# Per-layer semaphore container and sizing of the shared scratch buffer in a two-layer graph network kernel

A Trainium2 kernel in raw Bass, reviewed for correctness before it was run.

## The reference

~~~python
import numpy as np
import jax
import jax.numpy as jnp
def _softmax(x, axis=-1):
    return jax.nn.softmax(x, axis=axis)
def _gelu(x):
    return jax.nn.gelu(x, approximate=True)
def _silu(x):
    return jax.nn.silu(x)
def _sigmoid(x):
    return jax.nn.sigmoid(x)
def _layernorm(x, axis=-1, eps=1e-05):
    m = jnp.mean(x, axis=axis, keepdims=True)
    v = jnp.var(x, axis=axis, keepdims=True)
    return (x - m) / jnp.sqrt(v + eps)
def _scatter_add(tgt, idx, src, axis=0):
    return tgt.at[idx].add(src)
def _segment_sum(src, seg, n):
    return jax.ops.segment_sum(src, seg, n)
kernel_name = 'mk_gnn_resnorm_d2_gnn_r8_b892a2'
def setup_inputs(seed: int=0):
    np.random.seed(seed)
    _w = jnp.asarray
    def _rec_inputs():
        import jax
        import jax.numpy as jnp
        _gk = jax.random.key(seed)
        x = -0.0005121 + 1.001 * jax.random.normal(jax.random.fold_in(_gk, 1), (12500, 32), jnp.float32)
        src = jax.random.randint(jax.random.fold_in(_gk, 2), (200000,), 0, 12500, jnp.int32)
        dst = jnp.minimum((12500 * jax.random.uniform(jax.random.fold_in(_gk, 3), (200000,)) ** 2.0).astype(jnp.int32), 99999)
        _o = jnp.argsort(dst, stable=True)
        src = src[_o]
        dst = dst[_o]
        edge_attr_3 = 0.000844983 + 0.999762 * jax.random.normal(jax.random.fold_in(_gk, 11), (200000, 3), jnp.float32)
        edge_attr_32 = 0.000216709 + 1.00012 * jax.random.normal(jax.random.fold_in(_gk, 12), (200000, 32), jnp.float32)
        edge_attr_4 = 0.000714719 + 1.00021 * jax.random.normal(jax.random.fold_in(_gk, 13), (200000, 4), jnp.float32)
        edge_weight = jax.random.uniform(jax.random.fold_in(_gk, 15), (200000,), jnp.float32, 0.0, 1)
        return (x, src, dst, edge_attr_3, edge_attr_32, edge_attr_4, edge_weight)
    x, src, dst, edge_attr_3, edge_attr_32, edge_attr_4, edge_weight = _rec_inputs()
    def _L0_gnn_setup():
        import jax, jax.numpy as jnp
        import numpy as np
        MUL = 8
        N_NODES = 12500
        N_EDGES = 100000
        EDGE_DIM = 32
        MLP_DIM = 64
        W_NUMEL = 4 * MUL * MUL
        ALPHA = 0.25
        C110 = 1.0 / np.sqrt(3.0)
        SI_SCALE = 1.0 / np.sqrt(MUL)
        key = jax.random.key(seed)
        ks = jax.random.split(key, 10)
        node_attr = jax.random.normal(ks[0], (N_NODES, 4 * MUL), dtype=jnp.float32)
        edge_index = jax.random.randint(ks[1], (2, N_EDGES), 0, N_NODES, dtype=jnp.int64)
        edge_sh = jax.random.normal(ks[2], (N_EDGES, 4), dtype=jnp.float32)
        edge_feat = jax.random.normal(ks[3], (N_EDGES, EDGE_DIM), dtype=jnp.float32)
        W1 = jax.random.normal(ks[4], (EDGE_DIM, MLP_DIM), dtype=jnp.float32) / np.sqrt(EDGE_DIM)
        b1 = jnp.zeros((MLP_DIM,), dtype=jnp.float32)
        W2 = jax.random.normal(ks[5], (MLP_DIM, W_NUMEL), dtype=jnp.float32) / np.sqrt(MLP_DIM)
        b2 = jnp.zeros((W_NUMEL,), dtype=jnp.float32)
        si_w0 = jax.random.normal(ks[6], (MUL, MUL), dtype=jnp.float32)
        si_w1 = jax.random.normal(ks[7], (MUL, MUL), dtype=jnp.float32)
        return {'node_attr': node_attr, 'edge_index': edge_index, 'edge_sh': edge_sh, 'edge_feat': edge_feat, 'W1': W1, 'b1': b1, 'W2': W2, 'b2': b2, 'si_w0': si_w0, 'si_w1': si_w1}
    _L0_gnn_all = _L0_gnn_setup()
    _L0_gnn_in = {k: v for k, v in _L0_gnn_all.items() if k in ('W1', 'b1', 'W2', 'b2', 'si_w0', 'si_w1')}
    del _L0_gnn_all
    def _L1_gnn_setup():
        import jax, jax.numpy as jnp
        import numpy as np
        from math import factorial, pi, sqrt
        MUL = 8
        RS = [(MUL, 0), (MUL, 1)]
        N_NODES = 2500
        N_EDGES = 80000
        FEAT_DIM = sum((m * (2 * l + 1) for m, l in RS))
        R_DIM = sum((mo * mi * (2 * min(lo, li) + 1) for mo, lo in RS for mi, li in RS))
        HIDDEN = 64
        def _cg(j1, j2, j3, m1, m2, m3):
            if m1 + m2 != m3:
                return 0.0
            f = factorial
            pre = sqrt((2 * j3 + 1) * f(j3 + j1 - j2) * f(j3 - j1 + j2) * f(j1 + j2 - j3) / f(j1 + j2 + j3 + 1))
            pre *= sqrt(f(j3 + m3) * f(j3 - m3) * f(j1 - m1) * f(j1 + m1) * f(j2 - m2) * f(j2 + m2))
            kmin = max(0, j2 - j3 - m1, j1 - j3 + m2)
            kmax = min(j1 + j2 - j3, j1 - m1, j2 + m2)
            s = 0.0
            for k in range(kmin, kmax + 1):
                s += (-1) ** k / (f(k) * f(j1 + j2 - j3 - k) * f(j1 - m1 - k) * f(j2 + m2 - k) * f(j3 - j2 + m1 + k) * f(j3 - j1 - m2 + k))
            return pre * s
        def _w3j_complex(l1, l2, l3):
            w = np.zeros((2 * l1 + 1, 2 * l2 + 1, 2 * l3 + 1))
            for m1 in range(-l1, l1 + 1):
                for m2 in range(-l2, l2 + 1):
                    m3 = -(m1 + m2)
                    if abs(m3) <= l3:
                        w[m1 + l1, m2 + l2, m3 + l3] = (-1) ** (l1 - l2 - m3) / sqrt(2 * l3 + 1) * _cg(l1, l2, l3, m1, m2, -m3)
            return w
        def _A(l):
            A = np.zeros((2 * l + 1, 2 * l + 1), dtype=complex)
            A[l, l] = 1.0
            for m in range(1, l + 1):
                A[l + m, l + m] = (-1) ** m / sqrt(2)
                A[l + m, l - m] = 1.0 / sqrt(2)
                A[l - m, l - m] = 1j / sqrt(2)
                A[l - m, l + m] = -1j * (-1) ** m / sqrt(2)
            return A
        def real_w3j(l1, l2, l3):
            wc = _w3j_complex(l1, l2, l3).astype(complex)
            wr = np.einsum('abc,ma,nb,oc->mno', wc, _A(l1).conj(), _A(l2).conj(), _A(l3).conj())
            i = int(np.argmax(np.abs(wr)))
            ph = wr.flat[i] / abs(wr.flat[i])
            wr = wr / ph
            assert np.abs(wr.imag).max() < 1e-10
            return np.real(wr).astype(np.float32)
        _W3J = {}
        for _mo, _lo in RS:
            for _mi, _li in RS:
                for _lf in range(abs(_lo - _li), _lo + _li + 1):
                    if (_lo, _lf, _li) not in _W3J:
                        _W3J[_lo, _lf, _li] = jnp.asarray(real_w3j(_lo, _lf, _li))
        _NORM = []
        for _mo, _lo in RS:
            _num = sum((mi * (2 * min(_lo, li) + 1) for mi, li in RS))
            _NORM.append(sqrt(4.0 * pi) * sqrt(2.0 * _lo + 1.0) / sqrt(_num))
        _F_OFFS = [0] + list(np.cumsum([mi * (2 * li + 1) for mi, li in RS]))
        def spherical_harmonics(rel_vec):
            r = rel_vec / jnp.linalg.norm(rel_vec, axis=-1, keepdims=True)
            x, y, z = (r[:, 0], r[:, 1], r[:, 2])
            y0 = jnp.full_like(x, 0.5 / sqrt(pi))[:, None]
            c1 = sqrt(3.0 / (4.0 * pi))
            y1 = c1 * jnp.stack([y, z, x], axis=-1)
            c2a = 0.5 * sqrt(15.0 / pi)
            c2b = 0.25 * sqrt(5.0 / pi)
            c2c = 0.25 * sqrt(15.0 / pi)
            y2 = jnp.stack([c2a * x * y, c2a * y * z, c2b * (3.0 * z * z - 1.0), c2a * x * z, c2c * (x * x - y * y)], axis=-1)
            return jnp.concatenate([y0, y1, y2], axis=-1)
        key = jax.random.key(seed)
        ks = jax.random.split(key, 6)
        features = jax.random.normal(ks[0], (N_NODES, FEAT_DIM), dtype=jnp.float32)
        abs_distances = jax.random.uniform(ks[1], (N_EDGES,), dtype=jnp.float32, minval=0.1, maxval=1.0)
        rel_vec = jax.random.normal(ks[2], (N_EDGES, 3), dtype=jnp.float32)
        edge_index = jax.random.randint(ks[3], (2, N_EDGES), 0, N_NODES, dtype=jnp.int32)
        w1 = jax.random.normal(ks[4], (1, HIDDEN), dtype=jnp.float32)
        b1 = jnp.zeros((HIDDEN,), jnp.float32)
        w2 = jax.random.normal(ks[5], (HIDDEN, R_DIM), dtype=jnp.float32) / sqrt(HIDDEN)
        b2 = jnp.zeros((R_DIM,), jnp.float32)
        return {'features': features, 'abs_distances': abs_distances, 'rel_vec': rel_vec, 'edge_index': edge_index, 'w1': w1, 'b1': b1, 'w2': w2, 'b2': b2}
    _L1_gnn_all = _L1_gnn_setup()
    _L1_gnn_in = {k: v for k, v in _L1_gnn_all.items() if k in ('w1', 'b1', 'w2', 'b2')}
    del _L1_gnn_all
    return {'x': x, 'src': src, 'dst': dst, 'edge_attr_3': edge_attr_3, 'edge_attr_32': edge_attr_32, 'edge_attr_4': edge_attr_4, 'edge_weight': edge_weight, 'L0_gnn_W1': _L0_gnn_in['W1'], 'L0_gnn_b1': _L0_gnn_in['b1'], 'L0_gnn_W2': _L0_gnn_in['W2'], 'L0_gnn_b2': _L0_gnn_in['b2'], 'L0_gnn_si_w0': _L0_gnn_in['si_w0'], 'L0_gnn_si_w1': _L0_gnn_in['si_w1'], 'L1_gnn_w1': _L1_gnn_in['w1'], 'L1_gnn_b1': _L1_gnn_in['b1'], 'L1_gnn_w2': _L1_gnn_in['w2'], 'L1_gnn_b2': _L1_gnn_in['b2']}
def reference(x, src, dst, edge_attr_3, edge_attr_32, edge_attr_4, edge_weight, L0_gnn_W1, L0_gnn_b1, L0_gnn_W2, L0_gnn_b2, L0_gnn_si_w0, L0_gnn_si_w1, L1_gnn_w1, L1_gnn_b1, L1_gnn_w2, L1_gnn_b2):
    import jax
    import jax.numpy as jnp
    def _L0_gnn_ref(node_attr, edge_index, edge_sh, edge_feat, W1, b1, W2, b2, si_w0, si_w1):
        import jax, jax.numpy as jnp
        import numpy as np
        MUL = 8
        N_NODES = 12500
        N_EDGES = 100000
        EDGE_DIM = 32
        MLP_DIM = 64
        W_NUMEL = 4 * MUL * MUL
        ALPHA = 0.25
        C110 = 1.0 / np.sqrt(3.0)
        SI_SCALE = 1.0 / np.sqrt(MUL)
        n = node_attr.shape[0]
        e = edge_sh.shape[0]
        h = jax.nn.relu(edge_feat @ W1 + b1)
        w = (h @ W2 + b2).reshape(e, 4, MUL, MUL)
        w_000, w_011, w_101, w_110 = (w[:, 0], w[:, 1], w[:, 2], w[:, 3])
        s = node_attr[:, :MUL]
        v = node_attr[:, MUL:].reshape(n, MUL, 3)
        src, dst = (edge_index[0], edge_index[1])
        s_e = s[src]
        v_e = v[src]
        sh0 = edge_sh[:, 0]
        sh1 = edge_sh[:, 1:4]
        m0 = ALPHA * (jnp.einsum('ei,eio->eo', s_e * sh0[:, None], w_000) + C110 * jnp.einsum('eim,em,eio->eo', v_e, sh1, w_110))
        m1 = ALPHA * (jnp.einsum('ei,em,eio->eom', s_e, sh1, w_011) + jnp.einsum('eim,eio->eom', v_e * sh0[:, None, None], w_101))
        out0 = jax.ops.segment_sum(m0, dst, num_segments=n)
        out1 = jax.ops.segment_sum(m1.reshape(e, MUL * 3), dst, num_segments=n).reshape(n, MUL, 3)
        out0 = out0 + SI_SCALE * (s @ si_w0)
        out1 = out1 + SI_SCALE * jnp.einsum('nim,io->nom', v, si_w1)
        return jnp.concatenate([out0, out1.reshape(n, MUL * 3)], axis=-1)
    def _L1_gnn_ref(features, abs_distances, rel_vec, edge_index, w1, b1, w2, b2):
        import jax, jax.numpy as jnp
        import numpy as np
        from math import factorial, pi, sqrt
        MUL = 8
        RS = [(MUL, 0), (MUL, 1)]
        N_NODES = 2500
        N_EDGES = 80000
        FEAT_DIM = sum((m * (2 * l + 1) for m, l in RS))
        R_DIM = sum((mo * mi * (2 * min(lo, li) + 1) for mo, lo in RS for mi, li in RS))
        HIDDEN = 64
        def _cg(j1, j2, j3, m1, m2, m3):
            if m1 + m2 != m3:
                return 0.0
            f = factorial
            pre = sqrt((2 * j3 + 1) * f(j3 + j1 - j2) * f(j3 - j1 + j2) * f(j1 + j2 - j3) / f(j1 + j2 + j3 + 1))
            pre *= sqrt(f(j3 + m3) * f(j3 - m3) * f(j1 - m1) * f(j1 + m1) * f(j2 - m2) * f(j2 + m2))
            kmin = max(0, j2 - j3 - m1, j1 - j3 + m2)
            kmax = min(j1 + j2 - j3, j1 - m1, j2 + m2)
            s = 0.0
            for k in range(kmin, kmax + 1):
                s += (-1) ** k / (f(k) * f(j1 + j2 - j3 - k) * f(j1 - m1 - k) * f(j2 + m2 - k) * f(j3 - j2 + m1 + k) * f(j3 - j1 - m2 + k))
            return pre * s
        def _w3j_complex(l1, l2, l3):
            w = np.zeros((2 * l1 + 1, 2 * l2 + 1, 2 * l3 + 1))
            for m1 in range(-l1, l1 + 1):
                for m2 in range(-l2, l2 + 1):
                    m3 = -(m1 + m2)
                    if abs(m3) <= l3:
                        w[m1 + l1, m2 + l2, m3 + l3] = (-1) ** (l1 - l2 - m3) / sqrt(2 * l3 + 1) * _cg(l1, l2, l3, m1, m2, -m3)
            return w
        def _A(l):
            A = np.zeros((2 * l + 1, 2 * l + 1), dtype=complex)
            A[l, l] = 1.0
            for m in range(1, l + 1):
                A[l + m, l + m] = (-1) ** m / sqrt(2)
                A[l + m, l - m] = 1.0 / sqrt(2)
                A[l - m, l - m] = 1j / sqrt(2)
                A[l - m, l + m] = -1j * (-1) ** m / sqrt(2)
            return A
        def real_w3j(l1, l2, l3):
            wc = _w3j_complex(l1, l2, l3).astype(complex)
            wr = np.einsum('abc,ma,nb,oc->mno', wc, _A(l1).conj(), _A(l2).conj(), _A(l3).conj())
            i = int(np.argmax(np.abs(wr)))
            ph = wr.flat[i] / abs(wr.flat[i])
            wr = wr / ph
            assert np.abs(wr.imag).max() < 1e-10
            return np.real(wr).astype(np.float32)
        _W3J = {}
        for _mo, _lo in RS:
            for _mi, _li in RS:
                for _lf in range(abs(_lo - _li), _lo + _li + 1):
                    if (_lo, _lf, _li) not in _W3J:
                        _W3J[_lo, _lf, _li] = jnp.asarray(real_w3j(_lo, _lf, _li))
        _NORM = []
        for _mo, _lo in RS:
            _num = sum((mi * (2 * min(_lo, li) + 1) for mi, li in RS))
            _NORM.append(sqrt(4.0 * pi) * sqrt(2.0 * _lo + 1.0) / sqrt(_num))
        _F_OFFS = [0] + list(np.cumsum([mi * (2 * li + 1) for mi, li in RS]))
        def spherical_harmonics(rel_vec):
            r = rel_vec / jnp.linalg.norm(rel_vec, axis=-1, keepdims=True)
            x, y, z = (r[:, 0], r[:, 1], r[:, 2])
            y0 = jnp.full_like(x, 0.5 / sqrt(pi))[:, None]
            c1 = sqrt(3.0 / (4.0 * pi))
            y1 = c1 * jnp.stack([y, z, x], axis=-1)
            c2a = 0.5 * sqrt(15.0 / pi)
            c2b = 0.25 * sqrt(5.0 / pi)
            c2c = 0.25 * sqrt(15.0 / pi)
            y2 = jnp.stack([c2a * x * y, c2a * y * z, c2b * (3.0 * z * z - 1.0), c2a * x * z, c2c * (x * x - y * y)], axis=-1)
            return jnp.concatenate([y0, y1, y2], axis=-1)
        src, dst = (edge_index[0], edge_index[1])
        R = jax.nn.relu(abs_distances[:, None] @ w1 + b1) @ w2 + b2
        Y = spherical_harmonics(rel_vec)
        Fj = features[src]
        E = Fj.shape[0]
        msg_blocks = []
        r_off = 0
        for i, (mo, lo) in enumerate(RS):
            acc = jnp.zeros((E, mo, 2 * lo + 1), dtype=features.dtype)
            for j, (mi, li) in enumerate(RS):
                n_lf = 2 * min(lo, li) + 1
                sz = mo * mi * n_lf
                Rb = R[:, r_off:r_off + sz].reshape(E, mo, mi, n_lf)
                r_off += sz
                Fb = Fj[:, _F_OFFS[j]:_F_OFFS[j + 1]].reshape(E, mi, 2 * li + 1)
                for k, lf in enumerate(range(abs(lo - li), lo + li + 1)):
                    C = _W3J[lo, lf, li]
                    Yf = Y[:, lf * lf:(lf + 1) * (lf + 1)]
                    acc = acc + _NORM[i] * jnp.einsum('euv,ef,evi,ofi->euo', Rb[..., k], Yf, Fb, C)
            msg_blocks.append(acc.reshape(E, -1))
        msg = jnp.concatenate(msg_blocks, axis=-1)
        out = jnp.zeros((features.shape[0], msg.shape[1]), dtype=features.dtype)
        out = out.at[dst].add(msg)
        return out
    edge_index = jnp.stack([src, dst])
    x = _layernorm(x + _L0_gnn_ref(x, edge_index, edge_attr_4, edge_attr_32, L0_gnn_W1, L0_gnn_b1, L0_gnn_W2, L0_gnn_b2, L0_gnn_si_w0, L0_gnn_si_w1), axis=-1)
    x = _layernorm(x + _L1_gnn_ref(x, edge_weight, edge_attr_3, edge_index, L1_gnn_w1, L1_gnn_b1, L1_gnn_w2, L1_gnn_b2), axis=-1)
    return x
_drawn_inputs = setup_inputs
def setup_inputs(seed=0):
    import zlib
    import numpy as np
    out = dict(_drawn_inputs(seed))
    spreads = {'L0_gnn_b1': (0.0, 0.1),
     'L0_gnn_b2': (0.0, 0.1),
     'L1_gnn_b1': (0.0, 0.1),
     'L1_gnn_b2': (0.0, 0.1)}
    factors = {}
    for name, (base, spread) in spreads.items():
        noise = np.random.default_rng([zlib.crc32(name.encode()), seed]).standard_normal(out[name].shape)
        drawn = base * np.exp(spread * noise) if base else spread * noise
        out[name] = jnp.asarray(drawn.astype(out[name].dtype))
    for name, factor in factors.items():
        out[name] = (out[name] * factor).astype(out[name].dtype)
    return out
~~~

## The kernel before

This version passed the check below.

Parts that the change does not touch are left out, as marked.

~~~python
from contextlib import ExitStack
from math import pi, sqrt
from types import SimpleNamespace
import numpy as np
import concourse.bass as bass
from concourse import mybir
F32, BF16, I32 = mybir.dt.float32, mybir.dt.bfloat16, mybir.dt.int32
ALU = mybir.AluOpType
ACT = mybir.ActivationFunctionType
AX_X = mybir.AxisListType.X
P = 128
N_NODES, N_EDGES = 12500, 200000
MUL, FEAT = 8, 32
HID = 64
TILES = 8
CHUNK = TILES * P
RING = 4
CHUNKS = -(-N_EDGES // (CHUNK * RING)) * RING
ROUNDS = CHUNKS // RING
EDGES = CHUNKS * CHUNK
GROUP_TILES = 4
GROUPS = TILES // GROUP_TILES
N_GROUPS = CHUNKS * GROUPS
GROUP = GROUP_TILES * P
DST_ROWS = EDGES // (4 * GROUP)
BLOCKS = -(-N_NODES // P)
WINDOW = 2
PASSES_ALL = BLOCKS // WINDOW
SELF_CHUNKS = -(-BLOCKS // 4)
AHEAD = 1
MLP_USES = (ROUNDS + AHEAD, *[ROUNDS] * (RING - 1))
LN_EPS = 1e-5
W_COLS = (4 * MUL * MUL, 6 * MUL * MUL)
PROD_COLS = (6 * MUL * MUL, 10 * MUL * MUL)
SUM_COLS = (6 * MUL, 5 * MUL)
HALF_TILES = (4, 2)
HALVES = tuple(TILES // h for h in HALF_TILES)
HALVES_READY = tuple(CHUNKS * h + 2 for h in HALVES)
SCATTERS = (CHUNKS + 1) * GROUPS
ALPHA, C110, SI_SCALE = 0.25, 1.0 / sqrt(3.0), 1.0 / sqrt(MUL)
NORM0 = sqrt(4 * pi) / sqrt(2 * MUL)
NORM1 = sqrt(4 * pi) * sqrt(3.0) / sqrt(4 * MUL)
Y0, Y1 = 0.5 / sqrt(pi), sqrt(3.0 / (4 * pi))
K_00 = NORM0 * Y0
K_01 = NORM0 * Y1 / sqrt(3.0)
K_10 = NORM1 * Y1 / sqrt(3.0)
K_11_0 = NORM1 * Y0 / sqrt(3.0)
K_11_1 = NORM1 * Y1 / sqrt(6.0)
K_11_2 = NORM1 * sqrt(3.0 / (8 * pi))
class Steps:
    def __init__(self, eng, sem, base=0):
        self.eng, self.sem, self.base, self.n = eng, sem, base, 0
    def done(self, instruction):
        instruction.then_inc(self.sem, 1)
        self.n += 1
        return self.n
    def need(self, n):
        self.eng.wait_ge(self.sem, self.base + n)
def build(nc, x, x_nodes, x_self, src, dst, dst_rows, sh, feat, rel, dist, w1_0, b1_0, w2_0, si, w1_1, b1_1, w2_1,
          out):
    x1 = nc.dram_tensor("x1_rows", [BLOCKS * P, FEAT], F32).ap()
    y_dram = nc.dram_tensor("unit_vectors", [P, CHUNKS * TILES * 5], F32).ap()
    off_dram = nc.dram_tensor("window_offsets", [N_GROUPS], I32).ap()
    lo_dram = nc.dram_tensor("window_starts", [N_GROUPS], F32).ap()
    with ExitStack() as ctx:
        def sb(name, shape, dt=F32):
            return ctx.enter_context(nc.sbuf_tensor(name, shape, dt))
        def psum(name, shape, dt=F32):
            return ctx.enter_context(nc.psum_tensor(name, shape, dt))
        def sem(name):
            return ctx.enter_context(nc.semaphore(name))
        table = sb("table", [P, BLOCKS, FEAT])
        work = sb("work", [P, CHUNKS * TILES * 3])
        rel_sb = sb("rel_sb", [P, CHUNKS * TILES, 3])
        y_all = sb("y_all", [P, CHUNKS * TILES, 5])
        dst_i = sb("dst_i", [DST_ROWS, 4 * GROUP], I32)
        starts = sb("starts", [P, N_GROUPS])
        offs = sb("offs", [1, GROUPS + N_GROUPS], I32)
        xs = sb("xs", [P, SELF_CHUNKS, P])
        si_sb = sb("si_sb", [P, P])
        w1_sb = sb("w1_sb", [P, 4, HID])
        b1_sb = sb("b1_sb", [HID, 2])
        w1c_sb = sb("w1c_sb", [HID, 1])
        w2_sb = [sb(f"w2_sb{n}", [P, W_COLS[n]]) for n in range(2)]
        w2_tmp = sb("w2_tmp", [P, MUL, MUL])
        iota = sb("iota", [P, WINDOW * P])
        zeros = sb("zeros", [P, P], BF16)
        eps = sb("eps", [P, 1])
        lowest = sb("lowest", [DST_ROWS, 4])
        highest = sb("highest", [DST_ROWS, 4])
        span = sb("span", [DST_ROWS, 4])
        span_max = sb("span_max", [DST_ROWS, 2])
        fits = sb("fits", [DST_ROWS, 1])
        passes_f = sb("passes_f", [DST_ROWS, 1])
        passes_i = sb("passes_i", [DST_ROWS, 1], I32)
        off_f = sb("off_f", [DST_ROWS, 4])
        off_i = sb("off_i", [DST_ROWS, 4], I32)
        lo_f = sb("lo_f", [DST_ROWS, 4])
        node_a = sb("node_a", [P, BLOCKS])
        node_b = sb("node_b", [P, BLOCKS])
        node_c = sb("node_c", [P, BLOCKS])
        src_sb = [sb(f"src{z}", [P, TILES], I32) for z in range(RING)]
        dst_sb = [sb(f"dst{z}", [P, TILES], I32) for z in range(RING)]
        geo_sb = [sb(f"geo{z}", [P, TILES, 5]) for z in range(RING)]
        mlp_sb = [sb(f"mlp{z}", [P, CHUNK]) for z in range(RING)]
        rows = [sb(f"rows{z}", [P, TILES, FEAT]) for z in range(RING)]
        hidden = [sb(f"hidden{b}", [P, CHUNK]) for b in range(2)]
        ndst = [sb(f"ndst{b}", [P, TILES]) for b in range(2)]
        gap = [sb(f"gap{b}", [P, GROUP_TILES, WINDOW * P], BF16) for b in range(2)]
        onehot = [sb(f"onehot{b}", [P, TILES, WINDOW * P], BF16) for b in range(2)]
        parts = [sb(f"parts{b}", [P, TILES, 3, FEAT], BF16) for b in range(2)]
        prod = [sb(f"prod{b}", [P, max(h * c for h, c in zip(HALF_TILES, PROD_COLS))]) for b in range(2)]
        q_s = sb("q_s", [P, TILES, 2 * MUL])
        q_v = sb("q_v", [P, TILES, 3, 2 * MUL])
        q_v0 = q_v[:].rearrange("p t m c -> p (t m c)")[:, 0:TILES * 3 * MUL].rearrange(
            "p (t m i) -> p t m i", t=TILES, m=3)
        t_a = sb("t_a", [P, TILES, 3 * MUL])
        t_b = sb("t_b", [P, TILES, 3 * MUL])
        t_c = sb("t_c", [P, TILES, 3 * MUL])
        sums = sb("sums", [P, TILES, max(SUM_COLS)])
        msg = sb("msg", [P, TILES, FEAT])
        rest = sb("rest", [P, TILES, FEAT])
        rest2 = sb("rest2", [P, TILES, FEAT])
        wps = psum("wps", [P, 4 * 512])
        hps = psum("hps", [HID, CHUNK])
        acc = [psum(f"acc{g}", [P, 512]) for g in range(GROUPS)]
        loaded = {n: sem(f"{n}_loaded") for n in
                  ("dst_rows", "rel", "nodes", "self", "weights", "l1_weights", "starts", "offs")}
        windows_stored = sem("windows_stored")
        y_stored = sem("y_stored")
        windows_known = sem("windows_known")
        spans_reduced = sem("spans_reduced")
        spans_known = sem("spans_known")
        consts_ready = sem("consts_ready")
        iota_ready = sem("iota_ready")
        self_ready = sem("self_ready")
        self_added = sem("self_added")
        lengths_squared = sem("lengths_squared")
        lengths_ready = sem("lengths_ready")
        y_ready = sem("y_ready")
        w2_scaled = sem("w2_scaled")
        var_ready = sem("var_ready")
        std_ready = sem("std_ready")
        nodes_ready = sem("nodes_ready")
        x1_stored = sem("x1_stored")
        out_stored = sem("out_stored")
        setup_steps = sem("setup_steps")
        gather_turns = sem("gather_turns")
        windows_moved = sem("windows_moved")
        def layer_sems(n):
            return SimpleNamespace(
                src_loaded=[sem(f"l{n}_src_loaded{z}") for z in range(RING)],
                dst_loaded=[sem(f"l{n}_dst_loaded{z}") for z in range(RING)],
                geo_loaded=[sem(f"l{n}_geo_loaded{z}") for z in range(RING)],
                mlp_loaded=[sem(f"l{n}_mlp_loaded{z}") for z in range(RING)],
                rows_gathered=[sem(f"l{n}_rows_gathered{z}") for z in range(RING)],
                rows_used=[sem(f"l{n}_rows_used{z}") for z in range(RING)],
                dst_used=[sem(f"l{n}_dst_used{z}") for z in range(RING)],
                hidden_summed=[sem(f"l{n}_hidden_summed{z}") for z in range(RING)],
                hidden_ready=[sem(f"l{n}_hidden_ready{z}") for z in range(RING)],
                weights_ready=sem(f"l{n}_weights_ready"),
                weights_used=sem(f"l{n}_weights_used"),
                onehot_ready=sem(f"l{n}_onehot_ready"),
                parts_ready=sem(f"l{n}_parts_ready"),
                scattered=sem(f"l{n}_scattered"),
                acc_added=sem(f"l{n}_acc_added"),
                act_steps=sem(f"l{n}_act_steps"),
                dve_steps=sem(f"l{n}_dve_steps"),
            )
        layers = [layer_sems(0), layer_sems(1)]
        block = ctx.enter_context(nc.Block())
        def passes(eng):
            eng.wait_ge(windows_known, 1)
            return eng.value_load(passes_i[0:1, 0:1], min_val=1, max_val=PASSES_ALL)
        @block.sync
        def _(sp):
            sp.dma_start(dst_i[:], dst_rows).then_inc(loaded["dst_rows"], 16)
            sp.dma_start(rel_sb[:], rel).then_inc(loaded["rel"], 16)
            sp.dma_start(xs[:], x_self).then_inc(loaded["self"], 16)
            sp.dma_start(si_sb[:], si).then_inc(loaded["self"], 16)
            sp.dma_start(table[:], x_nodes).then_inc(loaded["nodes"], 16)
            sp.dma_start(w1_sb[:], w1_0).then_inc(loaded["weights"], 16)
            sp.dma_start(b1_sb[:, 0:1], b1_0).then_inc(loaded["weights"], 16)
            sp.dma_start(w2_sb[0][:], w2_0).then_inc(loaded["weights"], 16)
            sp.dma_start(w1c_sb[:], w1_1).then_inc(loaded["l1_weights"], 16)
            sp.dma_start(b1_sb[:, 1:2], b1_1).then_inc(loaded["l1_weights"], 16)
            sp.dma_start(w2_sb[1][:], w2_1).then_inc(loaded["l1_weights"], 16)
            sp.wait_ge(windows_known, 1)
            sp.dma_start(lo_dram.rearrange("(r c) -> r c", c=4), lo_f[:]).then_inc(windows_stored, 16)
            sp.dma_start(off_dram.rearrange("(r c) -> r c", c=4), off_i[:]).then_inc(windows_stored, 16)
            sp.wait_ge(windows_stored, 32)
            sp.dma_start(starts[:], lo_dram.unsqueeze(0).broadcast_to([P, N_GROUPS])).then_inc(loaded["starts"], 16)
            sp.dma_start(offs[:, GROUPS:], off_dram.unsqueeze(0)).then_inc(loaded["offs"], 16)
            sp.wait_ge(y_ready, 1)
            sp.dma_start(y_dram, y_all[:].rearrange("p t c -> p (t c)")).then_inc(y_stored, 16)
            sp.wait_ge(y_stored, 16)
            def load_mlp(n, k, z, times):
                s = layers[n]
                if n == 0:
                    sp.wait_ge(s.hidden_summed[z], times)
                    sp.dma_start(mlp_sb[z][:, 0:CHUNK // 4],
                                 feat[bass.ds(k, 1)].rearrange("k p c -> p (k c)")).then_inc(s.mlp_loaded[z], 16)
                else:
                    sp.wait_ge(s.hidden_ready[z], times)
                    sp.dma_start(mlp_sb[z][0:HID, :],
                                 dist[bass.ds(k, 1), :].broadcast_to([HID, CHUNK])).then_inc(s.mlp_loaded[z], 16)
            def stream(n, count):
                s = layers[n]
                if n == 1:
                    sp.wait_ge(x1_stored, 16)
                with sp.Fori(0, count) as j:
                    with sp.Fori(0, ROUNDS) as i:
                        for z in range(RING):
                            k = i * RING + z
                            u = j * ROUNDS + i
                            sp.wait_ge(s.rows_gathered[z], u * (16 * TILES))
                            sp.dma_start(src_sb[z][:], src[bass.ds(k, 1)].rearrange("k p t -> p (k t)")
                                         ).then_inc(s.src_loaded[z], 16)
                            load_mlp(n, k, z, j * MLP_USES[z] + i)
                            sp.wait_ge(s.dst_used[z], u)
                            sp.dma_start(dst_sb[z][:], dst[bass.ds(k, 1)].rearrange("k p t -> p (k t)")
                                         ).then_inc(s.dst_loaded[z], 16)
                            sp.wait_ge(s.rows_used[z], u)
                            if n == 0:
                                sp.dma_start(geo_sb[z][:, :, 0:4], sh[bass.ds(k, 1)].rearrange("k p t c -> p (k t) c")
                                             ).then_inc(s.geo_loaded[z], 16)
                            else:
                                sp.dma_start(geo_sb[z][:].rearrange("p t c -> p (t c)"),
                                             y_dram[:, bass.ds(k * (TILES * 5), TILES * 5)]
                                             ).then_inc(s.geo_loaded[z], 16)
                    load_mlp(n, CHUNKS, 0, j * (ROUNDS + 1) + ROUNDS)
            count = passes(sp)
            stream(0, count)
# ... lines 234 to 245 left out
        def _(pool):
# ... lines 247 to 249 left out
            nc.gpsimd.partition_all_reduce(span_max[:, 1:2], span_max[:, 0:1], DST_ROWS,
                                           bass.bass_isa.ReduceOp.max).then_inc(spans_known, 1)
            def gather(n, count):
                s = layers[n]
                table_rows = x if n == 0 else x1
                if n == 1:
                    pool.wait_ge(x1_stored, 16)
                with pool.Fori(0, count) as j:
                    with pool.Fori(0, ROUNDS) as i:
                        for z in range(RING):
                            pool.wait_ge(s.rows_used[z], j * ROUNDS + i)
                            pool.wait_ge(s.src_loaded[z], (j * ROUNDS + i) * 16 + 16)
                            pool.sem_inc(gather_turns, 1)
                            for t in range(TILES):
                                nc.gpsimd.indirect_dma_start(
                                    out=rows[z][:, t, :], out_offset=None, in_=table_rows,
                                    in_offset=bass.IndirectOffsetOnAxis(ap=src_sb[z][:, t:t + 1], axis=0),
                                ).then_inc(s.rows_gathered[z], 16)
            count = passes(pool)
            gather(0, count)
            gather(1, count)
        @block.scalar
        def _(act):
            act.wait_ge(lengths_squared, 1)
            work_n = work[:, 0:CHUNKS * TILES]
            nc.scalar.activation(work_n, work_n, ACT.Sqrt).then_inc(lengths_ready, 1)
            def hide(n, j, k, z, round_, first):
                s = layers[n]
                h = hidden[k % 2 if isinstance(k, int) else z % 2]
                if not first:
                    act.wait_ge(s.weights_ready, j * HALVES_READY[n] + (k - 1) * HALVES[n])
                if n == 0:
                    act.wait_ge(s.hidden_summed[z], j * MLP_USES[z] + round_ + 1)
                    nc.scalar.activation(h[0:HID, 0:512], hps[:, 0:512], ACT.Relu, bias=b1_sb[:, 0:1])
                    nc.scalar.activation(h[0:HID, 512:CHUNK], hps[:, 512:CHUNK], ACT.Relu, bias=b1_sb[:, 0:1]
                                         ).then_inc(s.hidden_ready[z], 1)
                else:
                    act.wait_ge(s.mlp_loaded[z], (j * MLP_USES[z] + round_) * 16 + 16)
                    nc.scalar.activation(h[0:HID, :], mlp_sb[z][0:HID, :], ACT.Relu, bias=b1_sb[:, 1:2],
                                         scale=w1c_sb[:, 0:1]).then_inc(s.hidden_ready[z], 1)
            def one_hots(n, j, i, z, steps):
                s = layers[n]
                b = z % 2
                k = i * RING + z
                act.wait_ge(s.dst_loaded[z], (j * ROUNDS + i) * 16 + 16)
                for g in range(GROUPS):
                    t0 = g * GROUP_TILES
# ... lines 297 to 300 left out
                steps.need(steps.n)
                act.nop().then_inc(s.dst_used[z], 1)
                act.wait_ge(s.scattered, j * SCATTERS + k * GROUPS)
                for g in range(GROUPS):
                    for t in range(GROUP_TILES):
# ... lines 306 to 308 left out
                for g in range(GROUPS):
                    t0 = g * GROUP_TILES
                    steps.need(steps.n - GROUPS + 1 + g)
                    ins = nc.scalar.activation(onehot[b][:, t0:t0 + GROUP_TILES, :], gap[g][:], ACT.Relu,
                                               scale=-1.0, bias=1.0)
                ins.then_inc(s.onehot_ready, 1)
            def loop(n, count):
                s = layers[n]
                per_round = RING * 2 * GROUPS
                with act.Fori(0, count) as j:
                    act.wait_ge(windows_moved, (0 if n == 0 else count) + j)
                    hide(n, j, 0, 0, 0, True)
                    with act.Fori(0, ROUNDS) as i:
# ... lines 322 to 326 left out
                        assert steps.n == per_round
                    act.wait_ge(s.weights_ready, j * HALVES_READY[n] + HALVES_READY[n])
            def deviations(n):
                act.wait_ge(var_ready, n + 1)
                nc.scalar.activation(node_b[:], node_a[:], ACT.Sqrt, scale=1.0 / FEAT, bias=eps[:, 0:1]
                                     ).then_inc(std_ready, 1)
            act.wait_ge(loaded["weights"], 48)
# ... lines 334 to 344 left out
        def _(pe):
# ... lines 346 to 354 left out
            def weigh(n, j, k, z, round_, first):
                s = layers[n]
                if n == 0:
                    pe.wait_ge(s.mlp_loaded[z], (j * MLP_USES[z] + round_) * 16 + 16)
                    if not first:
                        zp = (z - 1) % RING
                        pe.wait_ge(s.hidden_ready[zp], j * MLP_USES[zp] + round_ + (0 if z == 0 else 1))
                    for c in range(4):
                        ins = nc.tensor.matmul(hps[:, c * 256:(c + 1) * 256], w1_sb[:, c, :], mlp_sb[z][:, 0:256],
                                               start=True, stop=True)
                    ins.then_inc(s.hidden_summed[z], 1)
                pe.wait_ge(s.hidden_ready[z], j * MLP_USES[z] + round_ + 1)
                weigh_halves(n, j, k, z, (0, 1), first)
            def weigh_halves(n, j, k, z, halves, first=False):
                s = layers[n]
                for q in halves:
                    if not first:
                        pe.wait_ge(s.weights_used, (j * CHUNKS + k) * HALVES[n] + (q - 1))
                    for t in range(HALF_TILES[n]):
                        col = (q % 2) * 1024 + t * (1024 // HALF_TILES[n])
                        e0 = (q * HALF_TILES[n] + t) * P
                        ins = nc.tensor.matmul(wps[:, col:col + W_COLS[n]], hidden[z % 2][:, e0:e0 + P], w2_sb[n][:],
                                               start=True, stop=True)
                    ins.then_inc(s.weights_ready, 1)
            def scatter(n, j, i, z):
                s = layers[n]
                k = i * RING + z
                b = z % 2
                pe.wait_ge(s.onehot_ready, j * CHUNKS + k + 1)
                pe.wait_ge(s.parts_ready, j * CHUNKS + k + 1)
                for g in range(GROUPS):
                    pe.wait_ge(s.acc_added, j * SCATTERS + k * GROUPS + g + 1)
                    for w in range(WINDOW):
                        for t in range(GROUP_TILES):
                            for part in range(3):
                                tt = g * GROUP_TILES + t
                                ins = nc.tensor.matmul(acc[g][:, w * FEAT:(w + 1) * FEAT],
                                                       onehot[b][:, tt, w * P:(w + 1) * P], parts[b][:, tt, part, :],
                                                       start=(t == 0 and part == 0),
                                                       stop=(t == GROUP_TILES - 1 and part == 2))
                    ins.then_inc(s.scattered, 1)
            def loop(n, count):
                s = layers[n]
                with pe.Fori(0, count) as j:
                    pe.wait_ge(s.acc_added, j * SCATTERS)
                    for g in range(GROUPS):
                        nc.tensor.matmul(acc[g][:, 0:WINDOW * FEAT], zeros[:], zeros[:, 0:WINDOW * FEAT],
                                         start=True, stop=True).then_inc(s.scattered, 1)
                    weigh(n, j, 0, 0, 0, True)
                    with pe.Fori(0, ROUNDS) as i:
# ... lines 405 to 412 left out
            count = passes(pe)
            loop(0, count)
            pe.wait_ge(nodes_ready, 1)
            loop(1, count)
        @block.vector
        def _(dve):
            st = Steps(dve, setup_steps)
            def chain(instruction):
                st.need(st.done(instruction))
            for b in range(2):
                st.done(nc.vector.memset(hidden[b][HID:P, :], 0.0))
            st.done(nc.vector.memset(zeros[:], 0.0))
            st.done(nc.vector.memset(eps[:], LN_EPS))
            st.done(nc.vector.memset(offs[:, 0:GROUPS], 0))
            st.need(st.n)
            for b in range(2):
                chain(nc.vector.memset(hidden[b][HID:HID + 1, :], 1.0))
            dve.wait_ge(loaded["dst_rows"], 16)
            blk = work[0:DST_ROWS, 0:4 * GROUP]
            pad = work[0:DST_ROWS, 4 * GROUP:8 * GROUP]
            chain(nc.vector.tensor_single_scalar(dst_i[:], dst_i[:], 7, ALU.arith_shift_right))
            chain(nc.vector.tensor_copy(blk, dst_i[:]))
            st.done(nc.vector.tensor_scalar(pad, blk, 0.0, float(2 * BLOCKS), ALU.is_lt, ALU.mult))
            chain(nc.vector.tensor_reduce(highest[:], blk.rearrange("r (g e) -> r g e", g=4), AX_X, ALU.max))
            chain(nc.vector.tensor_tensor(blk, blk, pad, ALU.add))
            chain(nc.vector.tensor_reduce(lowest[:], blk.rearrange("r (g e) -> r g e", g=4), AX_X, ALU.min))
            chain(nc.vector.tensor_tensor(span[:], highest[:], lowest[:], ALU.subtract))
            nc.vector.tensor_reduce(span_max[:, 0:1], span[:], AX_X, ALU.max).then_inc(spans_reduced, 1)
            chain(nc.vector.tensor_scalar(lowest[:], lowest[:], float(BLOCKS - WINDOW), None, ALU.min))
            dve.wait_ge(spans_known, 1)
            chain(nc.vector.tensor_scalar(fits[:], span_max[:, 1:2], float(WINDOW) - 0.5, None, ALU.is_lt))
            chain(nc.vector.tensor_scalar(passes_f[:], fits[:], float(1 - PASSES_ALL), float(PASSES_ALL),
                                          ALU.mult, ALU.add))
            chain(nc.vector.tensor_copy(passes_i[:], passes_f[:]))
            chain(nc.vector.tensor_scalar(lo_f[:], lowest[:], fits[:, 0:1], float(P), ALU.mult, ALU.mult))
            chain(nc.vector.tensor_scalar(off_f[:], lowest[:], fits[:, 0:1], float(FEAT), ALU.mult, ALU.mult))
            chain(nc.vector.tensor_copy(off_i[:], off_f[:]))
            dve.nop().then_inc(windows_known, 1)
            dve.wait_ge(loaded["rel"], 16)
            sq = work[:].rearrange("p (t c) -> p t c", c=3)
            chain(nc.vector.tensor_tensor(sq, rel_sb[:], rel_sb[:], ALU.mult))
            chain(nc.vector.tensor_reduce(y_all[:, :, 0:1].rearrange("p t c -> p (t c)"), sq, AX_X, ALU.add))
            nc.vector.tensor_copy(work[:, 0:CHUNKS * TILES], y_all[:, :, 0:1].rearrange("p t c -> p (t c)")
                                  ).then_inc(lengths_squared, 1)
            dve.wait_ge(lengths_ready, 1)
            length = work[:, 0:CHUNKS * TILES]
            inv = work[:, CHUNKS * TILES:2 * CHUNKS * TILES]
            chain(nc.vector.reciprocal(inv, length))
            st.done(nc.vector.tensor_tensor(y_all[:, :, 0:2], rel_sb[:, :, 1:3],
                                            inv.unsqueeze(2).broadcast_to([P, CHUNKS * TILES, 2]), ALU.mult))
            chain(nc.vector.tensor_tensor(y_all[:, :, 2:5], rel_sb[:],
                                          inv.unsqueeze(2).broadcast_to([P, CHUNKS * TILES, 3]), ALU.mult))
            dve.nop().then_inc(y_ready, 1)
            dve.wait_ge(loaded["weights"], 48)
            v0 = w2_sb[0][:, 0:128].rearrange("p (o a i) -> p o a i", a=2, i=MUL)
            chain(nc.vector.tensor_scalar(w2_sb[0][:], w2_sb[0][:], ALPHA, None, ALU.mult))
            st.done(nc.vector.tensor_scalar(v0[:, :, 1, :], v0[:, :, 1, :], C110, None, ALU.mult))
            dve.wait_ge(loaded["l1_weights"], 48)
            ab = w2_sb[1][:, 0:128].rearrange("p (o a i) -> p o a i", a=2, i=MUL)
            cd = w2_sb[1][:, 128:256].rearrange("p (o a i) -> p o a i", a=2, i=MUL)
            ef = w2_sb[1][:, 256:384].rearrange("p (o a i) -> p o a i", a=2, i=MUL)
            st.done(nc.vector.tensor_scalar(ab[:, :, 0, :], ab[:, :, 0, :], K_00, None, ALU.mult))
            st.done(nc.vector.tensor_scalar(ab[:, :, 1, :], ab[:, :, 1, :], K_01, None, ALU.mult))
            st.done(nc.vector.tensor_scalar(cd[:, :, 0, :], cd[:, :, 0, :], K_10, None, ALU.mult))
            st.done(nc.vector.tensor_scalar(ef[:, :, 1, :], ef[:, :, 1, :], K_11_1, None, ALU.mult))
            chain(nc.vector.tensor_scalar(cd[:, :, 1, :], cd[:, :, 1, :], K_11_2, None, ALU.mult))
            chain(nc.vector.tensor_scalar(w2_tmp[:], cd[:, :, 1, :], -1.0 / 3.0, None, ALU.mult))
            chain(nc.vector.scalar_tensor_tensor(out=ef[:, :, 0, :], in0=ef[:, :, 0, :], scalar=K_11_0, in1=w2_tmp[:],
                                                 op0=ALU.mult, op1=ALU.add))
            dve.nop().then_inc(w2_scaled, 1)
            dve.wait_ge(loaded["nodes"], 16)
            for r in range(-(-SELF_CHUNKS // 4)):
                dve.wait_ge(self_ready, r + 1)
                b0, b1 = 16 * r, min(16 * r + 16, BLOCKS)
                chain(nc.vector.scalar_tensor_tensor(
                    out=table[:, b0:b1, :],
                    in0=wps[:, (r % 4) * 512:(r % 4) * 512 + (b1 - b0) * FEAT].rearrange("p (b f) -> p b f", f=FEAT),
                    scalar=SI_SCALE, in1=table[:, b0:b1, :], op0=ALU.mult, op1=ALU.add))
                dve.nop().then_inc(self_added, 1)
# ... lines 492 to 494 left out
            def add_sums(n, j, k):
                s = layers[n]
                flat = table[:].rearrange("p b f -> p (b f)")
                cols = [dve.value_load(offs[0:1, bass.ds(k * GROUPS + g, 1)], min_val=0,
                                       max_val=(BLOCKS - WINDOW) * FEAT) for g in range(GROUPS)]
                for g in range(GROUPS):
                    dve.wait_ge(s.scattered, j * SCATTERS + k * GROUPS + g + 1)
                    window = flat[:, bass.ds(cols[g], WINDOW * FEAT)]
                    ins = nc.vector.tensor_tensor(window, window, acc[g][:, 0:WINDOW * FEAT], ALU.add)
                    ins.then_inc(s.acc_added, 1)
                    dve.wait_ge(s.acc_added, j * SCATTERS + k * GROUPS + g + 1)
            def vec_im(ap):
                return ap.rearrange("p t (i m) -> p t i m", m=3)
            def vec_mi(ap):
                return ap.rearrange("p t (i m) -> p t m i", m=3)
            def prepare0(r, geo, steps):
                s_, v_ = r[:, :, 0:MUL], r[:, :, MUL:FEAT]
                sh0 = geo[:, :, 0:1]
                a = steps.done(nc.vector.tensor_tensor(
# ... lines 514 to 518 left out
                steps.need(a)
                return steps.done(nc.vector.tensor_reduce(q_s[:, :, MUL:2 * MUL], vec_im(t_a[:]), AX_X, ALU.add))
            def prepare1(r, geo, steps):
                s_, v_ = r[:, :, 0:MUL], r[:, :, MUL:FEAT]
                a = steps.done(nc.vector.tensor_tensor(
                    vec_im(t_a[:]), vec_im(v_), geo[:, :, 0:3].unsqueeze(2).broadcast_to([P, TILES, MUL, 3]), ALU.mult))
# ... lines 525 to 527 left out
                def y_times_v(out, y0, m0, count):
                    return steps.done(nc.vector.tensor_tensor(
                        out, vm[:, :, m0:m0 + count, :],
                        geo[:, :, y0:y0 + count].unsqueeze(3).broadcast_to([P, TILES, count, MUL]), ALU.mult))
# ... lines 532 to 539 left out
                steps.need(c)
                return steps.done(nc.vector.tensor_tensor(q_v[:, :, :, MUL:2 * MUL], left, right, ALU.subtract))
            def multiply0(q, r, steps):
                T = HALF_TILES[0]
# ... lines 544 to 550 left out
                nc.vector.tensor_tensor(
                    pr[:, :, 128:192].rearrange("p t (o i) -> p t o i", o=MUL),
                    w[:, :, 128:192].rearrange("p t (o i) -> p t o i", o=MUL),
                    r[:, t0:t0 + T, 0:MUL].unsqueeze(2).broadcast_to([P, T, MUL, MUL]), ALU.mult)
                return nc.vector.tensor_tensor(
                    pr[:, :, 192:384].rearrange("p t (m o i) -> p t m o i", m=3, o=MUL),
                    w[:, :, 192:256].rearrange("p t (o i) -> p t o i", o=MUL).unsqueeze(2)
                    .broadcast_to([P, T, 3, MUL, MUL]),
                    q_v0[:, t0:t0 + T].unsqueeze(3).broadcast_to([P, T, 3, MUL, MUL]), ALU.mult)
            def multiply1(q, r, steps):
                T = HALF_TILES[1]
                t0 = q * T
                C = 2 * MUL
                w = wps[:, (q % 2) * 1024:(q % 2) * 1024 + 1024].rearrange("p (t c) -> p t c", t=T)
                pr = prod[q % 2][:, 0:T * PROD_COLS[1]].rearrange("p (t c) -> p t c", t=T)
                nc.vector.tensor_tensor(
                    pr[:, :, 0:256].rearrange("p t (o c) -> p t o c", c=C),
                    w[:, :, 0:256].rearrange("p t (o c) -> p t o c", c=C),
                    q_s[:, t0:t0 + T, :].unsqueeze(2).broadcast_to([P, T, C, C]), ALU.mult)
                return nc.vector.tensor_tensor(
                    pr[:, :, 256:640].rearrange("p t (m o c) -> p t m o c", m=3, c=C),
                    w[:, :, 256:384].rearrange("p t (o c) -> p t o c", c=C).unsqueeze(2)
                    .broadcast_to([P, T, 3, MUL, C]),
                    q_v[:, t0:t0 + T].unsqueeze(3).broadcast_to([P, T, 3, MUL, C]), ALU.mult)
            def messages(n, j, i, z, steps):
                s = layers[n]
                k = i * RING + z
                r, geo = rows[z], geo_sb[z]
                T, H = HALF_TILES[n], HALVES[n]
                dve.wait_ge(s.rows_gathered[z], (j * ROUNDS + i) * (16 * TILES) + 16 * TILES)
                dve.wait_ge(s.geo_loaded[z], (j * ROUNDS + i) * 16 + 16)
                steps.need((prepare0, prepare1)[n](r, geo, steps))
                inner = MUL if n == 0 else 2 * MUL
                def reduce(q):
                    pr = prod[q % 2][:, 0:T * PROD_COLS[n]].rearrange("p (t o c) -> p t o c", t=T, c=inner)
                    dve.wait_ge(s.weights_used, (j * CHUNKS + k) * H + q + 1)
                    return steps.done(nc.vector.tensor_reduce(sums[:, q * T:(q + 1) * T, 0:SUM_COLS[n]], pr,
                                                              AX_X, ALU.add))
                for q in range(H):
                    dve.wait_ge(s.weights_ready, j * HALVES_READY[n] + k * H + q + 1)
                    (multiply0, multiply1)[n](q, r, steps).then_inc(s.weights_used, 1)
                    if q == 0:
                        add_sums(n, j, k)
# ... lines 594 to 610 left out
                steps.need(m)
                dve.nop().then_inc(s.rows_used[z], 1)
                pt = parts[z % 2]
                dve.wait_ge(s.scattered, j * SCATTERS + k * GROUPS)
                steps.need(steps.done(nc.vector.tensor_copy(pt[:, :, 0, :], msg[:])))
                steps.need(steps.done(nc.vector.tensor_tensor(rest[:], msg[:], pt[:, :, 0, :], ALU.subtract)))
                steps.need(steps.done(nc.vector.tensor_copy(pt[:, :, 1, :], rest[:])))
                nc.vector.tensor_tensor(pt[:, :, 2, :], rest[:], pt[:, :, 1, :], ALU.subtract
                                        ).then_inc(s.parts_ready, 1)
            def loop(n, count):
                s = layers[n]
                per_chunk = ((4, 9)[n] + HALVES[n] + 3 + 3)
                with dve.Fori(0, count) as j:
# ... lines 624 to 628 left out
                    add_sums(n, j, CHUNKS)
                    dve.wait_ge(s.onehot_ready, j * CHUNKS + CHUNKS)
                    nc.vector.tensor_scalar(offs[:], offs[:], WINDOW * FEAT, None, ALU.add)
                    nc.vector.tensor_scalar(starts[:], starts[:], float(WINDOW * P), None, ALU.add
# ... lines 633 to 655 left out
_OUT = ((N_NODES, FEAT), "float32")
def kernel(x, src, dst, edge_attr_3, edge_attr_32, edge_attr_4, edge_weight, L0_gnn_W1, L0_gnn_b1, L0_gnn_W2,
# ... lines 658 to 673 left out
    S = np.zeros((4, FEAT, 4, FEAT), np.float32)
# ... lines 675 to 712 left out
    for name, a in arrays.items():
        ins[f"in_{name}"] = np.ascontiguousarray(a)
        args[name] = nc.dram_tensor(f"in_{name}", a.shape, mybir.dt.from_np(a.dtype), kind="ExternalInput").ap()
    out = nc.dram_tensor("out_0", _OUT[0], F32, kind="ExternalOutput").ap()
# ... lines 717 to 720 left out
~~~

## The change

The change replaces the `SimpleNamespace` of per-layer semaphores with a small class, `LayerSemaphores`, and a helper `ring` that makes one semaphore per ring slot. It also states the size of the shared scratch buffer `work` as the maximum of its three uses: the edge vectors, the node table and the destination block scan. The view used for squared edge vectors is cut to exactly the columns it needs, so that it no longer depends on the buffer's full width. The schedule of the engines is meant to stay as it was.

~~~diff
--- before.py
+++ after.py
@@ -1,7 +1,6 @@
 from contextlib import ExitStack
 from math import pi, sqrt
-from types import SimpleNamespace
 import numpy as np
 import concourse.bass as bass
 from concourse import mybir
 F32, BF16, I32 = mybir.dt.float32, mybir.dt.bfloat16, mybir.dt.int32
@@ -69,9 +68,9 @@
             return ctx.enter_context(nc.psum_tensor(name, shape, dt))
         def sem(name):
             return ctx.enter_context(nc.semaphore(name))
         table = sb("table", [P, BLOCKS, FEAT])
-        work = sb("work", [P, CHUNKS * TILES * 3])
+        work = sb("work", [P, max(CHUNKS * TILES * 3, BLOCKS * FEAT, 8 * GROUP)])
         rel_sb = sb("rel_sb", [P, CHUNKS * TILES, 3])
         y_all = sb("y_all", [P, CHUNKS * TILES, 5])
         dst_i = sb("dst_i", [DST_ROWS, 4 * GROUP], I32)
         starts = sb("starts", [P, N_GROUPS])
@@ -146,29 +145,30 @@
         out_stored = sem("out_stored")
         setup_steps = sem("setup_steps")
         gather_turns = sem("gather_turns")
         windows_moved = sem("windows_moved")
-        def layer_sems(n):
-            return SimpleNamespace(
-                src_loaded=[sem(f"l{n}_src_loaded{z}") for z in range(RING)],
-                dst_loaded=[sem(f"l{n}_dst_loaded{z}") for z in range(RING)],
-                geo_loaded=[sem(f"l{n}_geo_loaded{z}") for z in range(RING)],
-                mlp_loaded=[sem(f"l{n}_mlp_loaded{z}") for z in range(RING)],
-                rows_gathered=[sem(f"l{n}_rows_gathered{z}") for z in range(RING)],
-                rows_used=[sem(f"l{n}_rows_used{z}") for z in range(RING)],
-                dst_used=[sem(f"l{n}_dst_used{z}") for z in range(RING)],
-                hidden_summed=[sem(f"l{n}_hidden_summed{z}") for z in range(RING)],
-                hidden_ready=[sem(f"l{n}_hidden_ready{z}") for z in range(RING)],
-                weights_ready=sem(f"l{n}_weights_ready"),
-                weights_used=sem(f"l{n}_weights_used"),
-                onehot_ready=sem(f"l{n}_onehot_ready"),
-                parts_ready=sem(f"l{n}_parts_ready"),
-                scattered=sem(f"l{n}_scattered"),
-                acc_added=sem(f"l{n}_acc_added"),
-                act_steps=sem(f"l{n}_act_steps"),
-                dve_steps=sem(f"l{n}_dve_steps"),
-            )
-        layers = [layer_sems(0), layer_sems(1)]
+        def ring(name):
+            return [sem(f"{name}{z}") for z in range(RING)]
+        class LayerSemaphores:
+            def __init__(self, n):
+                self.src_loaded = ring(f"l{n}_src_loaded")
+                self.dst_loaded = ring(f"l{n}_dst_loaded")
+                self.geo_loaded = ring(f"l{n}_geo_loaded")
+                self.mlp_loaded = ring(f"l{n}_mlp_loaded")
+                self.rows_gathered = ring(f"l{n}_rows_gathered")
+                self.rows_used = ring(f"l{n}_rows_used")
+                self.dst_used = ring(f"l{n}_dst_used")
+                self.hidden_summed = ring(f"l{n}_hidden_summed")
+                self.hidden_ready = ring(f"l{n}_hidden_ready")
+                self.weights_ready = sem(f"l{n}_weights_ready")
+                self.weights_used = sem(f"l{n}_weights_used")
+                self.onehot_ready = sem(f"l{n}_onehot_ready")
+                self.parts_ready = sem(f"l{n}_parts_ready")
+                self.scattered = sem(f"l{n}_scattered")
+                self.acc_added = sem(f"l{n}_acc_added")
+                self.act_steps = sem(f"l{n}_act_steps")
+                self.dve_steps = sem(f"l{n}_dve_steps")
+        layers = [LayerSemaphores(0), LayerSemaphores(1)]
         block = ctx.enter_context(nc.Block())
         def passes(eng):
             eng.wait_ge(windows_known, 1)
             return eng.value_load(passes_i[0:1, 0:1], min_val=1, max_val=PASSES_ALL)
@@ -448,9 +448,9 @@
             chain(nc.vector.tensor_scalar(off_f[:], lowest[:], fits[:, 0:1], float(FEAT), ALU.mult, ALU.mult))
             chain(nc.vector.tensor_copy(off_i[:], off_f[:]))
             dve.nop().then_inc(windows_known, 1)
             dve.wait_ge(loaded["rel"], 16)
-            sq = work[:].rearrange("p (t c) -> p t c", c=3)
+            sq = work[:, 0:CHUNKS * TILES * 3].rearrange("p (t c) -> p t c", c=3)
             chain(nc.vector.tensor_tensor(sq, rel_sb[:], rel_sb[:], ALU.mult))
             chain(nc.vector.tensor_reduce(y_all[:, :, 0:1].rearrange("p t c -> p (t c)"), sq, AX_X, ALU.add))
             nc.vector.tensor_copy(work[:, 0:CHUNKS * TILES], y_all[:, :, 0:1].rearrange("p t c -> p (t c)")
                                   ).then_inc(lengths_squared, 1)
~~~

## The check

The check is the build for the chip, then a run in the instruction-level simulator with its race detector on. The run must end, and the outputs must be finite and agree with the reference within bounds. The ways it can end:

A. it passes
B. a data race: two accesses to the same memory (SBUF, PSUM or DRAM) that nothing orders, a PSUM bank conflict among them
C. a semaphore race: a wait that different increments can meet, or an increment or clear that is not ordered with a wait and can change what the wait sees
D. deadlock or hang: instructions wait on each other for ever, whether the build finds the cycle, the simulator stops, or the run times out
E. NaN or inf turns up in an output or on the way
F. wrong values: finite, but they differ from the reference by more than the check allows
G. a read of memory that was never written or still holds another tile's data, or an access out of bounds
H. the build refuses the kernel: no space, an operand or instruction that the hardware rules do not allow, or a check of the builder such as low-precision accumulation
I. the chip stops the program with an error

## The review, before the run

The change touches three things: the width of `work`, the `sq` view of it, and how the per-layer semaphores are made. The previous version passed, so the question is whether any address, name, count or instruction differs.

**Width of `work`.** `CHUNKS` is ceil(200000 / 4096) × 4 = 49 × 4 = 196.
- `CHUNKS * TILES * 3` = 196 × 24 = 4704.
- `BLOCKS * FEAT` = 98 × 32 = 3136.
- `8 * GROUP` = 8 × 512 = 4096.

The maximum is 4704, the old width. The allocation and the addresses of everything after it are unchanged, so no space problem can appear.

**The `sq` view.** `work[:, 0:CHUNKS * TILES * 3]` is 0:4704, the whole buffer. The rearrange with `c=3` gives [128, 1568, 3], which matches `rel_sb`. A later partial view cannot conflict in a new way.

**Other views of `work`.**
- `blk` is columns 0:2048 and `pad` is 2048:4096, on `DST_ROWS` = 98 partitions; both fit.
- `length` is 0:1568 and `inv` is 1568:3136.
- ScalarE takes its square root in place between `lengths_squared` and `lengths_ready`. VectorE waits with `dve.wait_ge(lengths_ready, 1)` before the reciprocal. None of this moved.

**Semaphore container.** `ring` and `sem` are locals of `build`, and `__init__` reads them as closures. Class scope does not hide them. `n` is a parameter, so there is no late binding. Both instances are made at once, before any engine block, so a later rebinding of a name could not matter.

**Field by field.**
- Nine rings exist on both sides: `src_loaded`, `dst_loaded`, `geo_loaded`, `mlp_loaded`, `rows_gathered`, `rows_used`, `dst_used`, `hidden_summed`, `hidden_ready`.
- Eight single semaphores exist on both sides: `weights_ready`, `weights_used`, `onehot_ready`, `parts_ready`, `scattered`, `acc_added`, `act_steps`, `dve_steps`.
- No two fields share an object, and each list is built fresh per call, so the two layers do not alias.
- Names come out the same: `ring("l0_src_loaded")` makes `l0_src_loaded0` to `l0_src_loaded3`. Creation order also matches.

**Semaphore budget.** Each layer has 36 + 8 = 44, so two layers have 88. With 8 in `loaded` and 21 others the listed total is 117. The Trainium skill's overview gives 256 per NeuronCore.

**Counts against waits.** These are unchanged, and a sample holds.
- `rows_gathered` rises by 8 × 16 = 128 per trip, and VectorE waits for `16 * TILES` more each trip.
- `scattered` gets 2 from the zeroing matmuls and 196 × 2 from the chunks, which is 394 = `SCATTERS`.
- `weights_ready` per pass is 394 or 786 in `HALVES_READY`, which is the chunks' halves plus the look-ahead's two.
- Slot 0 of the MLP ring has 50 uses per pass, matching the extra `load_mlp(n, CHUNKS, 0, ...)`.

**PSUM.** `wps` takes 4 banks, `hps` 2 and the two `acc` tensors 2, which is 8 of 8, as before. Accumulation flags and their ordering by `acc_added` and `scattered` are untouched.

**Numerics and uninitialised reads.** No arithmetic, dtype, memset or DMA changed.

**Least trusted place.** The import of `SimpleNamespace` was removed. If an omitted line still used it, the build would stop with a name error. Its only visible use was `layer_sems`, which is gone. The visible code reads the layer object only through attributes such as `s.scattered`, and the class supplies every one. Omitted code that listed the object's attributes would still work on a plain instance.

Every suspicion about the changed lines closes: the same instructions are emitted with the same addresses and semaphores.

Chances: A 97%, B 0.5%, C 0.5%, D 0.4%, E 0.2%, F 0.4%, G 0.2%, H 0.7%, I 0.1%.

Forecast: A.

## The result

The version passed the check.

## Which parts matter

Each of these was run through the same check:

- the change without its part at lines 3 to 3 (from `from types import SimpleNamespace`) of the kernel before: passed the check
- the change without its part at lines 73 to 73 (from `work = sb("work", [P, CHUNKS * TILES * 3])`) of the kernel before: passed the check

## Why

The change leaves what the engines are told to do as it was. Each edited place gives the same tensor, view or semaphores as before at this problem's sizes.

**Width of `work`.** `CHUNKS` is 196, so `CHUNKS * TILES * 3` is 4704. The other two terms of the new `max` are `BLOCKS * FEAT` = 3136 and `8 * GROUP` = 4096. The first term wins, and the tensor keeps its old width. The run that left this part out and kept `work = sb("work", [P, CHUNKS * TILES * 3])` also passed, as equal widths predict.

**The squared-vector view.** `sq = work[:, 0:CHUNKS * TILES * 3]` covers columns 0 to 4703, which is all of `work`. Split by 3 it is [128, 1568, 3], the shape of `rel_sb`. At these sizes the old `work[:]` gives the same view.

The slice would matter only if another term of the `max` won. A width of 4096, for example, does not divide by 3. The `max` therefore needs the slice at sizes where another term wins. No run shows such a size.

**Sharing of `work` over time.** `blk` and `pad` take columns 0 to 4095 during the scan of destinations, and `sq` overwrites them later. Both are VectorE work, and the scan's steps are waited out through `chain` and `st.need` before `sq` is written. ScalarE takes the square root after `act.wait_ge(lengths_squared, 1)`, and VectorE goes on after `dve.wait_ge(lengths_ready, 1)`. None of these waits changed.

**The semaphore container.** Each of the nine `ring(...)` calls makes four fresh semaphores, and eight more are single, so a layer holds 44. They are set on `self`, once for `LayerSemaphores(0)` and once for `LayerSemaphores(1)`, with `n` in each name. Names and order are those of the old constructor. Every use seen, such as `s.scattered` or `s.rows_used[z]`, is an attribute read, which a plain object serves as well as a `SimpleNamespace`.

A small slip here could have hurt. If the two layers had shared one `scattered`, it would have entered layer 1 already at 394 for every pass of layer 0. Layer 1's waits count from zero, as in `dve.wait_ge(s.scattered, j * SCATTERS + k * GROUPS + g + 1)`. They would have been met before its matmuls ran. Giving two fields one semaphore would have mixed their counts in a similar way. Exchanging the names of two rings, or of two single semaphores, inside the constructor would only have changed labels, since each field would still hold semaphores of its own. None of these variants was run.

**The import.** Removing `SimpleNamespace` is safe if nothing else uses the name. The passing run of the whole change shows that no line executed in it does. The run that kept the import passed too, so the import is idle either way.

**What the evidence does not settle.** No run left out the class alone or the slice alone; these rest on reading the code. That the built programs are identical instruction by instruction was not compared. No run used another graph size, where the new `max` could take effect.

## On a chip

Nothing shown ran on a chip, so timing and on-chip results are open for both versions. The code keeps PSUM banks apart in time by semaphores such as `scattered`, `acc_added` and `weights_used`. The Trainium skill's page on PSUM says that two engines on one bank and quadrant at once raise an error, so those waits, unchanged here, are among the things a chip run would depend on.

## The review in hindsight

The forecast of A was right. Two steps decided it: evaluating the three terms of the `max` to 4704, 3136 and 4096, and comparing the semaphore fields one by one, nine rings and eight singles on each side. The passing run with the old width agrees with the first, though it does not by itself prove the widths equal.

The review marked the removed import as the least trusted place and gave the exact way it could fail, a name error at build. The pass of the whole change closes that doubt, which the visible code alone could not.

One point was left unsaid: the `max` needs the slice of `sq` once another term wins. The review treats the slice only as the whole buffer. It does not say that an uncut `work[:]` would stop fitting `rel_sb` as soon as another term won. This has no bearing on the result at these sizes.

## What to carry to other kernels

When a buffer's size becomes a maximum over its uses, put the real numbers in each term, then check every view that took the whole buffer, since such a view changes shape when another term wins. When a container of semaphores is rewritten, compare fields, names and instances one by one, and make sure that no two layers share an object whose waits count from zero. For a removed import, search the whole file for the name; a passing run, as here, speaks only for the lines it executed.
